# A change to a kernel

A Trainium2 kernel in Tile. Each change is traced through the code before it is run; then its result is given, and at the end why.

## The inputs

From the reference program:

~~~python
kernel_name = 'mk_gnn_ffn_d4_gnn_r32_202eb6'
~~~

The reference program's inputs, by name, type and shape:

~~~text
x: float32 [3125, 256]
src: int32 [50000]
dst: int32 [50000]
L0_gnn_W: float32 [256, 256]
L0_gnn_att_src: float32 [4, 64]
L0_gnn_att_dst: float32 [4, 64]
L0_gnn_bias: float32 [256]
L0_ffn_router_w: float32 [8, 256]
L0_ffn_w1: float32 [8, 256, 256]
L0_ffn_b1: float32 [8, 256]
L0_ffn_w2: float32 [8, 256, 256]
L0_ffn_b2: float32 [8, 256]
L1_gnn_W1: float32 [256, 256]
L1_gnn_a1_src: float32 [4, 64]
L1_gnn_a1_dst: float32 [4, 64]
L1_gnn_W2: float32 [256, 256]
L1_gnn_a2_src: float32 [1, 256]
L1_gnn_a2_dst: float32 [1, 256]
L1_ffn_U_i: float32 [256, 256]
L1_ffn_V_i: float32 [256, 256]
L1_ffn_b_i: float32 [256]
L1_ffn_U_f: float32 [256, 256]
L1_ffn_V_f: float32 [256, 256]
L1_ffn_b_f: float32 [256]
L1_ffn_U_c: float32 [256, 256]
L1_ffn_V_c: float32 [256, 256]
L1_ffn_b_c: float32 [256]
L1_ffn_U_o: float32 [256, 256]
L1_ffn_V_o: float32 [256, 256]
L1_ffn_b_o: float32 [256]
L2_gnn_W1: float32 [256, 256]
L2_gnn_b1: float32 [256]
L2_gnn_W2: float32 [256, 256]
L2_gnn_b2: float32 [256]
L2_gnn_W3: float32 [256, 256]
L2_gnn_b3: float32 [256]
L2_ffn_Wr: float32 [256, 8]
L2_ffn_br: float32 [8]
L2_ffn_ln_g: float32 [8, 256]
L2_ffn_ln_b: float32 [8, 256]
L2_ffn_W1: float32 [8, 256, 1024]
L2_ffn_b1: float32 [8, 1024]
L2_ffn_W2: float32 [8, 1024, 256]
L2_ffn_b2: float32 [8, 256]
L3_gnn_W: float32 [256, 256]
L3_ffn_Wg: float32 [256, 8]
L3_ffn_bg: float32 [8]
L3_ffn_W1: float32 [8, 256, 512]
L3_ffn_b1: float32 [8, 512]
L3_ffn_W2: float32 [8, 512, 256]
L3_ffn_b2: float32 [8, 256]
~~~

## The kernel

This version passes the check below. Parts that the changes do not touch are left out, as marked.

~~~python
from contextlib import ExitStack
import concourse.bass as bass
import concourse.tile as tile
from concourse import mybir
from concourse.ap import dram_disjoint_views
from concourse._compat import with_exitstack
from concourse.masks import make_identity
F32 = mybir.dt.float32
I32 = mybir.dt.int32
BF16 = mybir.dt.bfloat16
FP16 = mybir.dt.float16
AF = mybir.ActivationFunctionType
ALU = mybir.AluOpType
AX = mybir.AxisListType
PSUM = bass.MemoryType.PSUM
DRAM = bass.MemoryType.DRAM
P = 128
N = 3125
NT = 25
NP = NT * P
LAST = N - (NT - 1) * P
D = 256
KD = D // P
NH, HC = 4, 64
E = 8
EP, ET = 125, 400
DUMP = NP * NP
# ... lines 28 to 35 stand in the diff
ROUNDS = 5
SKIP = 20
TOL = 2.0**-16
EPS = 1e-5
NEG = -1.0e30
# ... lines 41 to 47 left out
class Net:
    def __init__(self, ctx, tc, w, out):
        self.tc, self.nc, self.w, self.out = tc, tc.nc, w, out
        nc = tc.nc
        const = ctx.enter_context(tc.tile_pool(name="const", bufs=1))
        dram = ctx.enter_context(tc.tile_pool(name="dram", bufs=1, space=DRAM))
# ... lines 54 to 56 left out
        self.ones = const.tile([P, P], F32, name="ones")
        nc.vector.memset(self.ones, 1.0)
        self.expo = const.tile([P, NT], F32, name="expo")
        nc.vector.memset(self.expo, -0.5)
        self.deg = const.tile([P, NT], F32, name="deg")
        self.real = const.tile([P, NT], F32, name="real")
# ... lines 63 to 69 stand in the diff
            out=self.after, in_=self.ones, compare_op=ALU.is_gt, fill=0.0, base=0,
            pattern=[[1, P]], channel_multiplier=-1,
        )
        self.ct = dram.tile([DUMP + P, 1], F32, name="ct")
        self.slot_views = dram_disjoint_views(self.slots, 8)
        self.result_views = dram_disjoint_views(self.results, 4)
        self.ctm = self.ct[0:DUMP, :].rearrange("(t p d) o -> p t (d o)", p=P, d=NP)
    def pool(self, ctx, name, bufs, **kw):
        if "space" not in kw:
            kw["reuse_waits"] = "tile"
        return ctx.enter_context(self.tc.tile_pool(name=name, bufs=bufs, **kw))
# ... lines 81 to 87 left out
    def load_row(self, pool, name, cols):
        t = pool.tile([P, cols], F32, name=name)
        self.nc.sync.dma_start(t, self.w[name].to_broadcast([P, cols]))
        return t
    def load_x(self):
# ... lines 93 to 95 left out
        for t0 in range(0, NT - 1, 6):
            rows = xin[t0 * P : (t0 + 6) * P, :]
            nc.sync.dma_start(self.x[:, t0 : t0 + 6, :], rows.rearrange("(t p) d -> p t d", p=P))
        nc.sync.dma_start(self.x[:LAST, NT - 1, :], xin[full:N, :])
    def store_x(self, t0, n):
        nc = self.nc
        whole = min(n, NT - 1 - t0)
        if whole > 0:
            rows = self.out[t0 * P : (t0 + whole) * P, :]
            nc.sync.dma_start(
                rows.rearrange("(t p) d -> p t d", p=P), self.x[:, t0 : t0 + whole, :]
# ... lines 107 to 123 stand in the diff
        def make(t0):
            mv = pool.tile([P, few, 2], F32, name=f"mv{t0}")
            rstd = pool.tile([P, few], F32, name=f"rstd{t0}")
            for j in range(few):
                st = pool.tile([P, 6], F32, name="bnst")
# ... lines 129 to 135 stand in the diff
                make(len(made) * few)
            mv, rstd = made[t // few]
            return mv[:, t % few, 0:1], rstd[:, t % few : t % few + 1]
        return of
    def normed(self, dst, src, stats, t):
        mean, rstd = stats(t)
        self.nc.vector.tensor_scalar(
            dst, src[:, t, :], mean, rstd, op0=ALU.subtract, op1=ALU.mult
        )
    def transposed(self, psum, dst, src):
# ... lines 146 to 150 left out
        return made.ins
    def in_line(self, turn, use, ahead=2):
        for t in range(NT + ahead):
            if t < NT:
                ins = turn(t)
            if t >= ahead:
                with self.tc.issue_after(ins):
                    use(t - ahead)
    def product(self, ps, xt, wt):
        for k in range(KD):
            self.nc.tensor.matmul(ps, xt[:, k, :], wt[:, k, :], start=(k == 0), stop=(k == KD - 1))
# ... lines 162 to 177 stand in the diff
            t = c.tile(shape, F32, name=name)
            nc.gpsimd.iota(
                t, pattern=pattern, base=0, channel_multiplier=channel,
                allow_small_or_imprecise_dtypes=True,
            )
            if to is None:
                return t
            short = to.tile(shape, FP16, name=name + "s")
            nc.vector.tensor_copy(short, t)
            return short
        starts = number("starts", [[WIN, 2 * HALF]])
# ... lines 189 to 197 stand in the diff
        below = c.tile(three, F32, name="below")
        nc.vector.tensor_tensor(
            below, pickf.unsqueeze(1).to_broadcast(three),
            starts[:EP, :].unsqueeze(2).to_broadcast(three), op=ALU.is_lt,
        )
        some = c.tile([EP, 2 * HALF], F32, name="some")
        nc.vector.tensor_reduce(some, below, AX.X, ALU.add)
        row = c.tile([HALF, 2], I32, name="row")
        first = c.tile([HALF, 2], F32, name="first")
        ps = psum.tile([P, 512], F32, name="tabp")
        for i in range(2):
            nc.tensor.matmul(
                ps[:HALF, i : i + 1], some[:, i * HALF : (i + 1) * HALF], self.ones[:EP, 0:1],
                start=True, stop=True,
            )
        nc.vector.tensor_scalar(
            first, ps[:HALF, :2], float(PICK), float(-PICK), op0=ALU.mult, op1=ALU.add
        )
# ... lines 216 to 229 stand in the diff
        low = c.tile(sides, F32, name="low")
        nc.vector.tensor_scalar(part, raw[:, :, :, 0], P - 1, None, op0=ALU.bitwise_and)
        nc.vector.tensor_copy(low, part)
        high = c.tile(sides, F32, name="high")
        nc.vector.tensor_scalar(part, raw[:, :, :, 0], 7, None, op0=ALU.logical_shift_right)
        nc.vector.tensor_copy(high, part)
        rel = c.tile(sides, F32, name="rel")
        nc.vector.tensor_copy(rel, raw[:, :, :, 1])
        for i in range(2):
            nc.vector.tensor_scalar(
                rel[:, i], rel[:, i], base[:, i : i + 1], None, op0=ALU.subtract
# ... lines 241 to 243 left out
        nc.vector.scalar_tensor_tensor(
            inside, rel, float(WIN), inside, op0=ALU.is_lt, op1=ALU.mult
        )
        key = c.tile(sides, F32, name="key")
        nc.vector.scalar_tensor_tensor(key, high, float(WIN), rel, op0=ALU.mult, op1=ALU.add)
        for t in (key, rel):
            nc.vector.scalar_tensor_tensor(t, t, 1.0, inside, op0=ALU.add, op1=ALU.mult)
# ... lines 251 to 257 stand in the diff
                    nc.tensor.transpose(
                        pt[:, j * HALF : (j + 1) * HALF], of[:, i, j * P : (j + 1) * P],
                        self.ident[:HALF, :HALF],
                    )
                nc.scalar.copy(
                    to[:, i * HALF : (i + 1) * HALF, :],
# ... lines 264 to 300 stand in the diff
            pr = psum.tile([P, 512], F32, name="tp")
            for j in range(n):
                nc.tensor.transpose(
                    pr[:, j * P : (j + 1) * P],
# ... lines 305 to 313 stand in the diff
            out = self.pool(ctx, "tabout", 2)
            keys = NT * WIN
            few, two = 8, 2
            block = 3 * P // WIN
            for w0 in range(0, 2 * HALF, block):
                n = min(block, 2 * HALF - w0)
                cols = out.tile([P, NT, block * WIN], F32, name="cols")
                for w in range(w0, w0 + n):
                    if w % few == 0:
                        four = [P, few // two, P, two * TILES]
                        lo = lows.tile(four, BF16, name="lo")
                        of = self.lowt[:, w : w + few, :]
                        nc.vector.tensor_tensor(
                            lo, of.rearrange("p (q two) j -> p q (two j)", two=two).unsqueeze(2)
                            .to_broadcast(four),
                            self.keys6.unsqueeze(1).to_broadcast(four), op=ALU.is_equal,
                        )
                    if w % two == 0:
                        four = [P, two, keys, TILES]
                        hi = hot.tile(four, BF16, name="hi")
                        nc.vector.tensor_tensor(
                            hi, self.keyt[:, w : w + two, :].unsqueeze(2).to_broadcast(four),
                            self.keys3.unsqueeze(1).to_broadcast(four), op=ALU.is_equal,
                        )
                    pa = acc.tile([P, 512], F32, name="pa")
                    for j in range(TILES):
                        nc.tensor.matmul(
                            pa[:, :keys], lo[:, w % few // two, :, w % two * TILES + j],
                            hi[:, w % two, :, j],
                            start=(j == 0), stop=(j == TILES - 1),
                        )
                    nc.scalar.copy(
# ... lines 346 to 351 stand in the diff
    def table_again(self):
        again = self.nc.values_load(self.left[0:1, 0:1], min_val=0, max_val=EP * ET)
        with self.tc.If(again > 0):
            self.zero_table()
            self.build_table()
    def zero_table(self):
        nc = self.nc
        with ExitStack() as ctx:
            z = self.pool(ctx, "zero", 1).tile([P, NP], F32, name="z")
# ... lines 361 to 364 left out
    def build_table(self):
        nc = self.nc
        with ExitStack() as ctx:
            c = self.pool(ctx, "edges", 1)
            wk = self.pool(ctx, "edgework", 3)
            psum = self.pool(ctx, "edgepsum", 4, space=PSUM)
            si = c.tile([EP, ET], I32, name="si")
            di = c.tile([EP, ET], I32, name="di")
            nc.sync.dma_start(si, self.w["src"].rearrange("(p t) -> p t", t=ET))
            nc.sync.dma_start(di, self.w["dst"].rearrange("(p t) -> p t", t=ET))
            before = c.tile([P, P], F32, name="before")
            nc.gpsimd.affine_select(
                out=before, in_=self.ones, compare_op=ALU.is_gt, fill=0.0, base=0,
                pattern=[[-1, P]], channel_multiplier=1,
            )
            dump = c.tile([P, 1], F32, name="dump")
            nc.gpsimd.iota(
                dump, pattern=[[0, 1]], base=DUMP, channel_multiplier=1,
# ... lines 383 to 395 left out
            for t0 in range(0, ET, 4):
                four = slice(t0, t0 + 4)
# ... lines 398 to 410 left out
                if (t0 + 4) % block == 0:
                    b = slice(t0 + 4 - block, t0 + 4)
                    first = wk.tile([EP, block], F32, name="first")
# ... lines 414 to 418 left out
            for t in range(ET):
                nc.gpsimd.indirect_dma_start(
                    out=self.ct,
                    out_offset=bass.IndirectOffsetOnAxis(ap=idx[:, t : t + 1], axis=0),
                    in_=cnt[:, t : t + 1],
                    in_offset=None,
                    compute_op=ALU.add,
                )
    def degrees(self, ctx, c, wk, di):
        nc = self.nc
        psum = self.pool(ctx, "degpsum", 1, space=PSUM)
        iota = c.tile([P, P], F32, name="iota")
        nc.gpsimd.iota(
            iota, pattern=[[1, P]], base=0, channel_multiplier=0,
# ... lines 433 to 443 left out
        pd = psum.tile([P, 512], F32, name="pd")
        eight = 8
        for t0 in range(0, ET, eight):
            hot = []
            for part, size in zip(parts, (NT, P)):
                three = [EP, eight, size]
                to = wk.tile(three, BF16, name=f"hot{size}")
# ... lines 451 to 475 left out
    def attention_weights(self, pool, name, att, nh):
# ... lines 477 to 479 left out
        for i, a in enumerate(att):
            row = self.load_row(pool, a, D)
# ... lines 482 to 495 left out
    def prepare(self, pool, psum, name, nh, hv):
# ... lines 497 to 507 left out
        pm = psum.tile([P, 512], F32, name="tp")
# ... lines 509 to 522 left out
        for t0, n in spans(5):
# ... lines 524 to 529 left out
    def sweep(self, ctx, name, nh, psum, source, target, begin, step, finish):
# ... lines 531 to 548 left out
        for i, (t0, n) in enumerate(chunks):
# ... lines 550 to 552 left out
            for s in range(NT):
                v = []
                for h in range(nh):
                    if h % two == 0:
                        pair = vpool.tile([P, two, wide * P], F32, name="v")
                    to = pair[:, h % two, :w]
# ... lines 559 to 574 left out
    def missed(self, pool, psum, name, den, need):
# ... lines 576 to 583 left out
        pc = psum.tile([P, 512], F32, name="tp")
        nc.tensor.matmul(pc[:1, :1], count, self.ones[:, 0:1], start=True, stop=True)
        return pc[:1, :1]
    def attend4(self, ctx, name, psum, hv, loops, need, done, ready=None):
        nc = self.nc
        nh = NH
        one = self.pool(ctx, name + "one", 1)
# ... lines 591 to 601 left out
        def step(acc, s, v):
            first, last, w = s == 0, s == NT - 1, v[0].shape[-1]
# ... lines 604 to 615 left out
        def finish(t0, n, acc):
            raw = one.tile([P, 3, 512], F32, name="raw")
# ... lines 618 to 620 left out
            def sums():
                pd = psum.tile([P, 4, P], F32, name="tp")
                for j in range(n):
                    nc.tensor.transpose(pd[:, j, :], raw[:, 2, j * P : (j + 1) * P], self.ident)
                den = dens[:, t0 : t0 + n, :]
                if loops:
                    nc.vector.tensor_add(den, pd[:, :n, ::32], owns[:, t0 : t0 + n, :])
                else:
                    nc.vector.tensor_copy(den, pd[:, :n, ::32])
                nc.vector.tensor_scalar(inv[:, :n, :], den, 1e-37, None, op0=ALU.max)
                nc.vector.reciprocal(inv[:, :n, :], inv[:, :n, :])
            def rows(j):
# ... lines 633 to 648 left out
            pieces = [sums]
# ... lines 650 to 659 left out
    def attend1(self, ctx, name, psum, hv, need, done):
        nc = self.nc
        one = self.pool(ctx, name + "one", 1)
# ... lines 663 to 686 left out
    def gnn0(self, experts):
        nc, x = self.nc, self.x
        with ExitStack() as ctx:
# ... lines 690 to 693 left out
            bad = c.tile([1, 1], I32, name="g0bad")
            with ExitStack() as inner:
                early = inner.enter_context(ExitStack())
                keep = self.pool(inner, "tab", 1)
                pc = self.pool(early, "g0proj", 1)
                self.load_x()
                wt = self.attention_weights(
                    pc, "L0_gnn_W", [f"L0_gnn_att_{side}" for side in ("src", "dst")], NH
                )
                work = self.pool(early, "tabwork", 1)
# ... lines 704 to 710 stand in the diff
                    xn = pw.tile([P, D], F32, name="xn")
                    self.normed(xn, x, stats, t)
                    xts[t] = pw.tile([P, KD, P], F32, name="xt")
                    xts["normed"] = nc.vector.scalar_tensor_tensor(
                        x[:, t, :], x[:, t, :], -1.0, xn, op0=ALU.add, op1=ALU.add
# ... lines 716 to 725 stand in the diff
            def done(t, num, inv):
                rows = wk.tile([P, NH, HC], F32, name="rows")
                for h in range(NH):
                    nc.scalar.mul(rows[:, h, :], num[:, h, :], inv[:, h : h + 1])
                r = rows.rearrange("p h c -> p (h c)")
# ... lines 731 to 738 left out
            with ExitStack() as inner:
                psum = self.pool(inner, "g0aps", 2, space=PSUM)
                missed = self.attend4(inner, "g0a", psum, hv, True, self.real, done, experts.front)
                nc.vector.tensor_copy(bad, missed)
                experts.plan(self.pool(inner, "g0plan", 1))
            again = nc.values_load(bad[0:1, 0:1], min_val=0, max_val=P * NT * NH)
        with self.tc.If(again > 0):
            self.load_x()
            self.gnn0_general()
            with ExitStack() as ctx:
                psum = self.pool(ctx, "g0againps", 2, space=PSUM)
                experts.begin(ctx)
                for t0, n in spans(4):
                    for piece in experts.front(psum, t0, n):
                        piece()
                experts.plan(self.pool(ctx, "g0plan2", 1))
    def gnn1(self):
# ... lines 756 to 758 left out
        with ExitStack() as ctx:
# ... lines 760 to 768 left out
            with ExitStack() as first:
# ... lines 770 to 772 left out
                with ExitStack() as inner, self.tc.using_default_side("right"):
                    pc = self.pool(inner, "g1proj", 1)
# ... lines 775 to 780 left out
                    xts = {}
                    def turn(t):
                        xn = pw.tile([P, D], F32, name="xn")
                        self.normed(xn, x, stats, t)
                        xts[t] = pw.tile([P, KD, P], F32, name="xt")
# ... lines 786 to 788 left out
                def between(t, num, inv):
                    rows = wk.tile([P, NH, HC], F32, name="rows")
# ... lines 791 to 821 left out
        for a, to in ((att[0], a_src), (att[1], a_dst)):
# ... lines 823 to 829 left out
    def attend(self, ctx, name, nh, loops, hv, scores, done):
# ... lines 831 to 835 left out
        one = self.pool(ctx, name + "one", 1)
        two = self.pool(ctx, name + "two", 2)
        accp = self.pool(ctx, name + "acc", 1, space=PSUM)
        psum = self.pool(ctx, name + "ps", 3, space=PSUM)
        for t0, n in spans(wide):
# ... lines 841 to 904 left out
            raw = one.tile([HC + 1, NH, cw], F32, name="raw")
            for h in range(NH):
                nc.scalar.copy(raw[:, h, :w], acc[h][: HC + 1, :w])
            for j in range(n):
# ... lines 909 to 917 left out
                rows = two.tile([P, NH, HC], F32, name="rows")
# ... lines 919 to 927 left out
    def gnn0_general(self):
        nc, x = self.nc, self.x
        with ExitStack() as ctx:
# ... lines 931 to 934 left out
            with ExitStack() as inner:
                pc = self.pool(inner, "gen_g0proj", 1)
# ... lines 937 to 958 left out
    def gnn1_general(self):
        nc, x = self.nc, self.x
        with ExitStack() as ctx:
# ... lines 962 to 966 left out
            with ExitStack() as first:
                c1 = self.pool(first, "gen_g1const1", 1)
                hv1, scores1 = self.layer_tiles(c1, "gen_g1a", NH)
                with ExitStack() as inner:
                    pc = self.pool(inner, "gen_g1proj", 1)
# ... lines 972 to 998 left out
        for t0, n in spans(wide):
# ... lines 1000 to 1017 left out
        for t0, n in spans(wide):
# ... lines 1019 to 1032 left out
    def gcn(self, name, weights, biases, loops, experts):
        nc, x = self.nc, self.x
        with ExitStack() as ctx:
# ... lines 1036 to 1053 left out
            else:
                experts.open_weights(0)
                experts.open_weights(1)
                some = c.tile([P, NT], F32, name="some")
# ... lines 1058 to 1063 left out
            xts = {}
            def turn(t):
                xn = wk.tile([P, D], F32, name="xn")
                self.normed(xn, x, stats, t)
                xts[t] = wk.tile([P, KD, P], F32, name="xt")
# ... lines 1069 to 1078 left out
            for i in range(len(weights) - 1):
                after = (other, last)[i].tile([P, NT, D], F32, name="hs")
# ... lines 1081 to 1105 left out
    def recurrence(self):
        nc, x = self.nc, self.x
        Q, R, NG = 4, 32, 3
        J = D // Q
        W = NG * J
        G, L = GROUPS, CHUNK
        T = G * R * L
        with ExitStack() as ctx:
# ... lines 1114 to 1117 left out
            for q in range(Q):
                row = self.w["lstm_b"][:, q].rearrange("o g j -> o (g j)")
# ... lines 1120 to 1130 left out
            ends = c.tile([P, 2, G, J], F32, name="ends")
# ... lines 1132 to 1160 left out
            with ExitStack() as inner:
# ... lines 1162 to 1173 left out
                def round_(begin=0):
                    first = wk.tile([P, 2, J], F32, name="first")
# ... lines 1176 to 1187 left out
                    def carried(g):
                        to = wk.tile([P, J], F32, name=f"hc{g}")
# ... lines 1190 to 1195 left out
                    for s in range(begin, L):
                        for g in range(G):
# ... lines 1198 to 1215 left out
                            made = nc.vector.scalar_tensor_tensor(
# ... lines 1217 to 1248 left out
                nc.vector.tensor_reduce(count, moved, AX.XYZ, ALU.add)
                pc = pst.tile([P, 512], F32, name="pc")
                nc.tensor.matmul(pc[:1, :1], count, self.ones[:, 0:1], start=True, stop=True)
                nc.vector.tensor_copy(bad, pc[:1, :1])
            moved_any = nc.values_load(bad[0:1, 0:1], min_val=0, max_val=2 * G * J * P)
            with self.tc.If(moved_any > 0):
                with ExitStack() as inner:
                    wk = self.pool(inner, "lwork2", 3)
                    psum = [self.pool(inner, f"lps2{g}", 2, space=PSUM) for g in range(G)]
                    with self.tc.For_i(0, G * R - ROUNDS + 1, 1):
                        round_()
            with ExitStack() as inner:
                hall = self.pool(inner, "lall", 1).tile([P, KD, NP], F32, name="hall")
                nc.gpsimd.memset(hall[:, :, T:], 0.0)
                for k in range(KD):
                    nc.vector.tensor_scalar(
                        hall[:, k, :T].rearrange("p (b g s) -> p g s b", g=G, s=L),
                        hist[:, :, :, k, :], 0.5, None, op0=ALU.mult,
                    )
                psum = self.pool(inner, "loutps", 4, space=PSUM)
# ... lines 1269 to 1274 left out
                    xs = x[:, t, :].rearrange("p (q k r) -> p k q r", k=KD, r=R)
                    nc.vector.tensor_add(
                        xs, xs, po[:, :D].rearrange("p (k q r) -> p k q r", k=KD, r=R)
                    )
# ... lines 1279 to 1290 stand in the diff
        self.b2 = net.load(c, b2, [E, D])
        self.params = net.w[name + "_params"]
        three = [P, NT, E]
        self.logits = c.tile(three, F32, name="logits")
        self.sel = c.tile(three, F32, name="sel")
        self.pos = c.tile(three, F32, name="pos")
        self.slotf = c.tile([P, NT, 2], F32, name="slotf")
        self.sloti = c.tile([P, NT, 2], I32, name="sloti")
# ... lines 1299 to 1305 stand in the diff
        nc.gpsimd.iota(
            self.place, pattern=[[0, 1]], base=0, channel_multiplier=1,
            allow_small_or_imprecise_dtypes=True,
        )
        self.rows_to = c.tile([P, NT, 2], F32, name="rowsto")
        nc.gpsimd.iota(
            self.rows_to, pattern=[[2 * P, NT], [1, 2]], base=0, channel_multiplier=2,
            allow_small_or_imprecise_dtypes=True,
        )
        self.share = c.tile([P, NT, 2], F32, name="share")
# ... lines 1316 to 1321 stand in the diff
            nc.vector.memset(self.earlier[:, e, 0:e], 1.0)
    def begin(self, ctx):
        self.wk = self.net.pool(ctx, self.name + "front", 2)
        self.big = self.net.pool(ctx, self.name + "frontrows", 4 // self.few)
        self.nc.vector.tensor_copy(self.upto, self.first)
    def open_weights(self, which):
        nc, size = self.nc, 2 * self.hid
        with self.tc.using_default_side("right"):
            pool = self.net.pool(self.ctx, self.name + f"w{which}", 1)
            t = self.mats[which] = pool.tile([P, E * size], F32, name="w")
# ... lines 1332 to 1338 left out
    def normalized(self, src, dsts):
        nc, n = self.nc, len(src)
        mv = self.wk.tile([P, self.few, 2], F32, name="mv")
# ... lines 1342 to 1345 left out
        rstd = self.wk.tile([P, self.few], F32, name="rstd")
        nc.vector.tensor_scalar(rstd[:, :n], mv[:, :n, 1], EPS, None, op0=ALU.add)
        nc.gpsimd.tensor_tensor(rstd[:, :n], rstd[:, :n], self.net.expo[:, :n], op=ALU.pow)
        for j, x in enumerate(src):
            nc.vector.tensor_scalar(
                dsts[j], x, mv[:, j, 0:1], rstd[:, j : j + 1], op0=ALU.subtract, op1=ALU.mult
            )
    def front(self, psum, t0, n):
        nc, net, wk, x = self.nc, self.net, self.wk, self.net.x
        few = self.few
# ... lines 1356 to 1358 left out
        def norm():
            rows = got["rows"] = self.big.tile([P, few, 2, D + 1], F32, name="rows")
            to = [rows[:, j, 0, :D] for j in range(n)]
# ... lines 1362 to 1375 left out
        def route():
# ... lines 1377 to 1380 left out
            three, four = [P, n, E], [P, n, E, E]
# ... lines 1382 to 1388 left out
            tied = self.big.tile([P, few, E, E], F32, name="tied")[:, :n]
            ahead = self.big.tile([P, few, E, E], F32, name="ahead")[:, :n]
            nc.vector.tensor_tensor(tied, other, mine, op=ALU.is_equal)
            nc.vector.tensor_mul(tied, tied, self.earlier.unsqueeze(1).to_broadcast(four))
            nc.vector.tensor_tensor(ahead, other, mine, op=ALU.is_gt)
            nc.vector.tensor_add(ahead, ahead, tied)
            nc.vector.tensor_reduce(sel, ahead, AX.X, ALU.add)
            nc.vector.tensor_scalar(sel, sel, 2.0, None, op0=ALU.is_lt)
            if t0 + n == NT:
                nc.vector.tensor_mul(sel, sel, net.real[:, ts].unsqueeze(2).to_broadcast(three))
        def place():
# ... lines 1400 to 1403 left out
            nc.tensor.matmul(pr[:, :w], net.after, flat, start=True, stop=True)
            nc.tensor.matmul(pr[:, w : 2 * w], net.ones, flat, start=True, stop=True)
            for j in range(n):
                nc.vector.tensor_add(pos[:, j, :], pr[:, j * E : (j + 1) * E], self.upto)
                nc.vector.tensor_add(
                    self.upto, self.upto, pr[:, w + j * E : w + (j + 1) * E]
                )
            far = float(2**17)
            slots = self.slotf[:, ts, :]
            q = wk.tile([P, few, E], F32, name="q")[:, :n]
            nc.vector.scalar_tensor_tensor(q, pos, -far, sel, op0=ALU.add, op1=ALU.mult)
            nc.vector.tensor_reduce(slots[:, :, 0], q, AX.X, ALU.min)
            nc.vector.tensor_scalar(slots[:, :, 0], slots[:, :, 0], far, None, op0=ALU.add)
            q = wk.tile([P, few, E], F32, name="q")[:, :n]
            nc.vector.tensor_mul(q, pos, sel)
# ... lines 1419 to 1424 stand in the diff
            for r in range(2):
                nc.gpsimd.indirect_dma_start(
                    out=net.slot_views[(2 * t + r) % len(net.slot_views)],
                    out_offset=bass.IndirectOffsetOnAxis(ap=self.sloti[:m, t, r : r + 1], axis=0),
# ... lines 1429 to 1434 stand in the diff
        count = pool.tile([P, E], F32, name="count")
        nc.vector.tensor_sub(count, self.upto, self.first)
        whole = pool.tile([P, E], I32, name="whole")
        nc.vector.tensor_scalar(whole, count, float(P - 1), None, op0=ALU.add)
# ... lines 1439 to 1446 left out
        number = pool.tile([P, SLOTS], F32, name="number")
        nc.gpsimd.iota(
            number, pattern=[[1, SLOTS]], base=0, channel_multiplier=0,
            allow_small_or_imprecise_dtypes=True,
        )
        experts = pool.tile([P, E], F32, name="experts")
        nc.gpsimd.iota(
            experts, pattern=[[1, E]], base=0, channel_multiplier=0,
# ... lines 1455 to 1457 left out
        nc.vector.tensor_tensor(
            past, number.unsqueeze(2).to_broadcast(three),
            last.unsqueeze(1).to_broadcast(three), op=ALU.is_ge,
        )
        expert = pool.tile([P, SLOTS], F32, name="expert")
        nc.vector.tensor_reduce(expert, past, AX.X, ALU.add)
        nc.vector.tensor_mul(past, past, tiles.unsqueeze(1).to_broadcast(three))
        start = pool.tile([P, SLOTS], F32, name="start")
        nc.vector.tensor_reduce(start, past, AX.X, ALU.add)
        nc.vector.tensor_tensor(
            past, expert.unsqueeze(2).to_broadcast(three),
            experts.unsqueeze(1).to_broadcast(three), op=ALU.is_equal,
        )
        nc.vector.tensor_mul(past, past, count.unsqueeze(1).to_broadcast(three))
        left = pool.tile([P, SLOTS], F32, name="left")
        nc.vector.tensor_reduce(left, past, AX.X, ALU.add)
        nc.vector.tensor_sub(start, number, start)
        nc.vector.scalar_tensor_tensor(
            left, start, float(-P), left, op0=ALU.mult, op1=ALU.add
        )
        nc.vector.tensor_scalar(self.valid, left, self.place, None, op0=ALU.is_gt)
        nc.gpsimd.iota(
            self.result_rows, pattern=[[P, SLOTS]], base=2 * NP, channel_multiplier=1,
            allow_small_or_imprecise_dtypes=True,
        )
        regs = self.regs
        nc.vector.scalar_tensor_tensor(
            start, expert, float(E), start, op0=ALU.is_lt, op1=ALU.mult
        )
        nc.vector.tensor_scalar(expert, expert, float(E - 1), None, op0=ALU.min)
        nc.vector.tensor_copy(regs[:, :, 0], expert[0:1, :])
        nc.vector.tensor_scalar(
            regs[:, :, 1], expert[0:1, :], float(2 * self.hid), None, op0=ALU.mult
# ... lines 1491 to 1500 stand in the diff
        three = [P, NT, E]
        comb = self.sel
        if self.weighted:
            col = pool.tile([P, NT], F32, name="col")
            nc.vector.tensor_reduce(col, self.logits, AX.X, ALU.max)
            pr = pool.tile(three, F32, name="pr")
            nc.vector.tensor_sub(pr, self.logits, col.unsqueeze(2).to_broadcast(three))
            nc.scalar.activation(pr, pr, AF.Exp)
            nc.vector.tensor_mul(comb, comb, pr)
            nc.vector.tensor_reduce(col, comb, AX.X, ALU.add)
            nc.vector.tensor_scalar(col, col, 1e-37, None, op0=ALU.max)
            nc.vector.reciprocal(col, col)
            nc.vector.tensor_mul(comb, comb, col.unsqueeze(2).to_broadcast(three))
        share = self.share
        for r in range(2):
            mine = pool.tile(three, F32, name="mine")
            nc.vector.tensor_tensor(
                mine, self.pos, self.slotf[:, :, r : r + 1].to_broadcast(three), op=ALU.is_equal
            )
            nc.vector.tensor_mul(mine, mine, comb)
            nc.vector.tensor_reduce(share[:, :, r], mine, AX.X, ALU.add)
# ... lines 1522 to 1524 left out
    def run(self, planned=False):
        nc, net, tc, x = self.nc, self.net, self.tc, self.net.x
# ... lines 1527 to 1530 left out
        with ExitStack() as ctx:
            if self.mats[1] is None:
# ... lines 1533 to 1535 left out
            w1, w2 = self.mats
# ... lines 1537 to 1539 left out
            wk = net.pool(inner, self.name + "work", 2)
            psum = net.pool(inner, self.name + "ps", 2, space=PSUM)
            psh = net.pool(inner, self.name + "psh", 3, space=PSUM)
            pst = net.pool(inner, self.name + "pst", 2, space=PSUM)
            psy = net.pool(inner, self.name + "psy", 1, space=PSUM)
            state = {}
            def load(i):
                e = nc.values_load(
                    self.regs[0:1, i, 0:1], SP_ONLY, min_val=0, max_val=E - 1,
# ... lines 1549 to 1555 stand in the diff
                nc.sync.dma_start(rows, net.slots[bass.ds(at, P), :])
                par = xp.tile([P, pcols], F32, name="par")
                nc.sync.dma_start(
                    par, self.params[bass.ds(e, 1), :, :].rearrange("e p c -> (e p) c")
                )
                state[i] = {"rows": rows, "par": par}
            def turn(i):
# ... lines 1563 to 1565 left out
                for k in range(KD):
                    nc.tensor.transpose(
                        pt[:, k * P : (k + 1) * P], st["rows"][:, k * P : (k + 1) * P], net.ident
# ... lines 1569 to 1578 left out
                to = st["to"] = wk.tile([P, 1], I32, name="to")
                mine = self.result_rows[:, i : i + 1]
                nc.vector.copy_predicated(mine, self.valid[:, i : i + 1], st["rows"][:, D : D + 1])
                nc.vector.tensor_copy(to, mine)
            def expand(i):
                st = state[i]
                off = nc.values_load(
                    self.regs[0:1, i, 1:2], PE_ONLY, min_val=0, max_val=(E - 1) * 2 * hid,
                    skip_runtime_bounds_check_because="clamped on the chip",
# ... lines 1588 to 1613 left out
            def shrink(i):
                st = state.pop(i)
                py = psy.tile([P, 512], F32, name="py")
# ... lines 1617 to 1623 left out
                nc.gpsimd.indirect_dma_start(
                    out=net.result_views[i % len(net.result_views)],
                    out_offset=bass.IndirectOffsetOnAxis(ap=st["to"], axis=0),
# ... lines 1627 to 1644 left out
            for t0, n in spans(3):
                got = rp.tile([P, 3, 2, D], F32, name="got")
                full = min(n, NT - 1 - t0)
                if full:
                    nc.sync.dma_start(
                        got[:, :full],
                        net.results[2 * t0 * P : 2 * (t0 + full) * P, :].rearrange(
# ... lines 1652 to 1654 left out
                if t0 + n == NT:
                    nc.sync.dma_start(
                        got[:LAST, n - 1],
                        net.results[2 * (NT - 1) * P : 2 * N, :].rearrange(
# ... lines 1659 to 1661 left out
                for j in range(n):
                    t = t0 + j
                    m = P if t < NT - 1 else LAST
                    for r in range(2):
                        nc.vector.scalar_tensor_tensor(
                            x[:m, t, :], got[:m, j, r, :], share[:m, t, r : r + 1], x[:m, t, :],
                            op0=ALU.mult, op1=ALU.add,
                        )
                if self.store:
                    net.store_x(t0, n)
@with_exitstack
def gnn_ffn_kernel(ctx: ExitStack, tc: tile.TileContext, w, out: bass.AP):
    net = Net(ctx, tc, w, out)
# ... lines 1675 to 1681 stand in the diff
    net.gnn1()
    net.recurrence()
    with ExitStack() as part:
        f2 = Experts(
            net, part, "f2", 1024, "L2_ffn_Wr", "L2_ffn_W1", "L2_ffn_b1", "L2_ffn_W2", "L2_ffn_b2",
# ... lines 1687 to 1699 left out
def laid_out(inputs):
# ... lines 1701 to 1724 left out
    for part, to in (("U", "lstm_u"), ("V", "lstm_v"), ("b", "lstm_b")):
        gate = [a[f"L1_ffn_{part}_{g}"].reshape(-1, *quarters) for g in gates]
        a[to] = np.stack(gate, axis=2)
    edges = np.stack([a["src"], a["dst"]], axis=1)
# ... lines 1729 to 1748 left out
~~~

## The check

Each version is built for the chip and then run in the instruction-level simulator with its race detector on. The run must end, and the outputs must be finite and agree with the reference within bounds. A version can fail by a data race, a semaphore race, a deadlock, NaN or inf, wrong values, a read of memory that it has not written, or a refusal by the build. The simulator fills memory that was never written with NaN and refuses most reads of bytes that still belong to an earlier tile. Tile gives a tile its slot at its first write; tiles of one tag take their slots in the order in which the code first writes them, while other ready work may be reordered; a deadlock over slots is found when the kernel is built.

## Change 1, to the kernel above

~~~diff
--- before.py
+++ after.py
@@ -28,8 +28,10 @@
 GRP = 5
 WIN, HALF = 16, 100
 CAP, RUN, PICK = 384, 32, 25
-RUNS = EP * ET // RUN + 1
 TILES = CAP // P
+RUNS = EP * ET // RUN + 1 + (TILES - 1) * (P // RUN)
+TAIL = 5
+EACH = NP + TAIL * P
 SLOTS = (2 * N + E * (P - 1)) // P
 PE_ONLY, SP_ONLY = (mybir.EngineType.PE,), (mybir.EngineType.SP,)
 GROUPS, CHUNK = 2, 49
@@ -63,7 +65,7 @@
         nc.vector.memset(self.real, 1.0)
         nc.vector.tensor_reduce(self.real[:, NT - 1 :], self.ident[:, 0:LAST], AX.X, ALU.add)
         self.stash = dram.tile([P, NT * D], F32, name="stash")
-        self.slots = dram.tile([E * NP, D + 1], F32, name="slots")
+        self.slots = dram.tile([E * EACH, D + 1], F32, name="slots")
         self.results = dram.tile([2 * NP + SLOTS * P, D], F32, name="results")
         self.after = const.tile([P, P], F32, name="after")
         nc.gpsimd.affine_select(
@@ -107,17 +109,6 @@
             )
         if t0 + n == NT:
             nc.sync.dma_start(self.out[(NT - 1) * P : N, :], self.x[:LAST, NT - 1, :])
-    def clear_slots(self, pool):
-        nc = self.nc
-        z = pool.tile([P, D + 1], F32, name="z")
-        nc.vector.memset(z, 0.0)
-        nc.sync.dma_start(self.results[2 * NP : 2 * NP + P, :], z[:, :D])
-        many, pieces = E * NP // P, 8
-        rows = self.slots.rearrange("(p s r) d -> p s r d", p=P, s=pieces)
-        for s in range(pieces):
-            nc.sync.dma_start(
-                rows[:, s], z.unsqueeze(1).to_broadcast([P, many // pieces, D + 1])
-            )
     def norm_stats(self, pool, src):
         nc, few = self.nc, 5
         made = []
@@ -129,7 +120,9 @@
                 nc.vector.bn_stats(st, src[:, t0 + j, :])
                 nc.vector.bn_aggr(mv[:, j, :], st)
             nc.vector.tensor_scalar(rstd, mv[:, :, 1], EPS, None, op0=ALU.add)
-            nc.gpsimd.tensor_tensor(rstd, rstd, self.expo[:, :few], op=ALU.pow)
+            self.last_pow = nc.gpsimd.tensor_tensor(
+                rstd, rstd, self.expo[:, :few], op=ALU.pow
+            ).ins
             made.append((mv, rstd))
         def of(t):
             while len(made) * few < min(t + 3, NT):
@@ -162,16 +155,15 @@
     def edges_by_window(self, ctx, c, keep):
         nc = self.nc
         psum = self.pool(ctx, "tabps", 2, space=PSUM)
-        one = self.pool(ctx, "tabdeg", 1, space=PSUM)
         dram = self.pool(ctx, "tabdram", 1, space=DRAM)
         edges = self.w["edges"]
         picks = c.tile([EP, ET // PICK], I32, name="picks")
         nc.sync.dma_start(
             picks, self.w["dst"].rearrange("(p c s) -> p c s", c=ET // PICK, s=PICK)[:, :, 0]
         )
-        runs = dram.tile([RUNS, 2 * CAP], I32, name="runs")
+        runs = dram.tile([RUNS, 2 * P], I32, name="runs")
         nc.sync.dma_start(
-            runs, bass.AP(edges.tensor, edges.offset, [[2 * RUN, RUNS], [1, 2 * CAP]])
+            runs, bass.AP(edges.tensor, edges.offset, [[2 * RUN, RUNS], [1, 2 * P]])
         )
         def number(name, pattern, rows=P, to=None, channel=0):
             shape = [rows] + [size for step, size in pattern]
@@ -189,9 +181,9 @@
         base = number("base", [[WIN * HALF, 2]], HALF, channel=WIN)
         self.keys3 = number("keys3", [[1, NT * WIN], [0, TILES]], to=keep)
         self.keys6 = number("keys6", [[1, P], [0, 2 * TILES]], to=keep)
-        rows32 = number("rows32", [[1, 2 * WIN], [0, 2 * TILES]], to=c)
-        ones16 = c.tile([P, 1], BF16, name="ones16")
-        nc.vector.memset(ones16, 1.0)
+        self.rows32 = number("rows32", [[1, 2 * WIN], [0, 2 * TILES]], to=keep)
+        self.ones16 = keep.tile([P, 1], BF16, name="ones16")
+        nc.vector.memset(self.ones16, 1.0)
         pickf = c.tile([EP, ET // PICK], F32, name="pickf")
         nc.vector.tensor_copy(pickf, picks)
         three = [EP, 2 * HALF, ET // PICK]
@@ -216,14 +208,26 @@
         nc.vector.tensor_scalar(first, first, 0.0, None, op0=ALU.max)
         nc.vector.tensor_copy(row, first)
         nc.vector.tensor_scalar(row, row, RUN.bit_length() - 1, None, op0=ALU.logical_shift_right)
+        rows = c.tile([HALF, 2, TILES], I32, name="rows")
+        for j in range(TILES):
+            nc.vector.tensor_scalar(
+                rows[:, :, j], row, float(j * P // RUN), None, op0=ALU.add
+            )
+        return runs, rows, base, psum
+    def edges_by_column(self, c, keep, after, runs, rows, base, psum):
+        nc = self.nc
         raw = c.tile([HALF, 2, CAP, 2], I32, name="raw")
-        for i in range(2):
-            nc.gpsimd.indirect_dma_start(
-                out=raw[:, i].rearrange("p e c -> p (e c)"), out_offset=None, in_=runs,
-                in_offset=bass.IndirectOffsetOnAxis(ap=row[:, i : i + 1], axis=0),
-            )
-        return raw, base, rows32, ones16, psum, one
-    def edges_by_column(self, c, keep, raw, base, rows32, ones16, psum, one):
+        with self.tc.issue_after(self.last_pow):
+            for i in range(2):
+                for j in range(TILES):
+                    nc.gpsimd.indirect_dma_start(
+                        out=raw[:, i, j * P : (j + 1) * P].rearrange("p e c -> p (e c)"),
+                        out_offset=None, in_=runs,
+                        in_offset=bass.IndirectOffsetOnAxis(ap=rows[:, i, j : j + 1], axis=0),
+                    )
+        with self.tc.issue_after(after):
+            self.numbers_by_column(c, keep, raw, base, psum)
+    def numbers_by_column(self, c, keep, raw, base, psum):
         nc = self.nc
         sides = [HALF, 2, CAP]
         part = c.tile(sides, I32, name="part")
@@ -251,7 +255,7 @@
             nc.vector.tensor_scalar(t, t, -1.0, None, op0=ALU.add)
         turned = []
         for name, of in (("relt", rel), ("lowt", low), ("keyt", key)):
-            to = (keep if name != "relt" else c).tile([P, 2 * HALF, TILES], FP16, name=name)
+            to = keep.tile([P, 2 * HALF, TILES], FP16, name=name)
             for i in range(2):
                 pt = psum.tile([P, 512], F32, name="tabp")
                 for j in range(TILES):
@@ -264,37 +268,43 @@
                     pt[:, : TILES * HALF].rearrange("p (j w) -> p w j", w=HALF),
                 )
             turned.append(to)
-        relt, self.lowt, self.keyt = turned
+        self.relt, self.lowt, self.keyt = turned
+    def count_degrees(self, ctx, c):
+        nc = self.nc
+        relt = self.relt
+        one = self.pool(ctx, "tabdeg", 1, space=PSUM)
+        self.left = c.tile([1, 1], I32, name="left")
         odd = relt.rearrange("p (q two) j -> p q two j", two=2)[:, :, 1, :]
         out = c.tile([P, HALF, TILES], FP16, name="outside")
         nc.vector.tensor_scalar(out, odd, 0.0, float(WIN), op0=ALU.is_ge, op1=ALU.mult)
         nc.vector.tensor_add(odd, odd, out)
         pd = one.tile([P, 512], F32, name="pd")
-        quarter = HALF // 4
+        quarter = HALF // 10
         four = [P, quarter, 2 * WIN, 2 * TILES]
         pairs = relt.rearrange("p (q two) j -> p q (two j)", two=2)
-        for q0 in range(0, HALF, quarter):
+        def some(q0):
             hot = c.tile(four, BF16, name=f"same{q0 // quarter % 2}")
             nc.vector.tensor_tensor(
                 hot, pairs[:, q0 : q0 + quarter].unsqueeze(2).to_broadcast(four),
-                rows32.unsqueeze(1).to_broadcast(four), op=ALU.is_equal,
+                self.rows32.unsqueeze(1).to_broadcast(four), op=ALU.is_equal,
             )
             for q in range(q0, q0 + quarter):
                 t, r = divmod(q, 4)
                 for j in range(2 * TILES):
                     nc.tensor.matmul(
-                        pd[r * 32 : (r + 1) * 32, t : t + 1], hot[:, q - q0, :, j], ones16,
+                        pd[r * 32 : (r + 1) * 32, t : t + 1], hot[:, q - q0, :, j], self.ones16,
                         start=(j == 0), stop=(j == 2 * TILES - 1), tile_position=(0, r * 32),
                     )
-        nc.vector.tensor_scalar(self.deg, pd[:, :NT], 1.0, None, op0=ALU.add)
-        matched = c.tile([P, 1], F32, name="matched")
-        nc.vector.tensor_reduce(matched, pd[:, :NT], AX.X, ALU.add)
-        pm = psum.tile([P, 512], F32, name="tabp")
-        nc.tensor.matmul(pm[:1, :1], matched, self.ones[:, 0:1], start=True, stop=True)
-        self.left = keep.tile([1, 1], I32, name="left")
-        nc.vector.tensor_scalar(
-            self.left, pm[:1, :1], -1.0, float(EP * ET), op0=ALU.mult, op1=ALU.add
-        )
+        def sums():
+            nc.vector.tensor_scalar(self.deg, pd[:, :NT], 1.0, None, op0=ALU.add)
+            matched = c.tile([P, 1], F32, name="matched")
+            nc.vector.tensor_reduce(matched, pd[:, :NT], AX.X, ALU.add)
+            pm = one.tile([P, 512], F32, name="pm")
+            nc.tensor.matmul(pm[:1, :1], matched, self.ones[:, 0:1], start=True, stop=True)
+            nc.vector.tensor_scalar(
+                self.left, pm[:1, :1], -1.0, float(EP * ET), op0=ALU.mult, op1=ALU.add
+            )
+        return [lambda q0=q0: some(q0) for q0 in range(0, HALF, quarter)] + [sums]
     def on_all_partitions(self, to, col, psum):
         nc = self.nc
         for t0, n in spans(4):
@@ -305,9 +315,10 @@
                     col[:, t0 + j : t0 + j + 1].to_broadcast([P, P]), self.ident,
                 )
             nc.scalar.copy(to[:, t0 * P : (t0 + n) * P], pr[:, : n * P])
-    def table(self):
+    def table(self, keep):
         nc = self.nc
         with ExitStack() as ctx:
+            others = self.count_degrees(ctx, keep)
             acc = self.pool(ctx, "tabacc", 4, space=PSUM)
             lows = self.pool(ctx, "tablow", 2)
             hot = self.pool(ctx, "tabhot", 3)
@@ -346,6 +357,8 @@
                         cols[:, :, (w - w0) * WIN : (w - w0 + 1) * WIN],
                         pa[:, :keys].rearrange("p (t d) -> p t d", d=WIN),
                     )
+                    if others and w % 16 == 15:
+                        others.pop(0)()
                 nc.sync.dma_start(
                     self.ctm[:, :, w0 * WIN : (w0 + n) * WIN], cols[:, :, : n * WIN]
                 )
@@ -704,7 +717,7 @@
                 edges = self.edges_by_window(inner, work, keep)
                 pw = self.pool(early, "g0projwork", 4)
                 psum = self.pool(early, "g0projps", 4, space=PSUM)
-                self.clear_slots(pc)
+                nc.sync.dma_start(self.results[2 * NP : 2 * NP + P, :], experts.z[:, :D])
                 stats = self.norm_stats(pc, x)
                 xts = {}
                 def turn(t):
@@ -716,10 +729,9 @@
                     ).ins
                     return self.transposed(psum, xts[t], xn)
                 self.in_line(turn, lambda t: self.values(psum, xts[t], wt, hv, t))
-                with self.tc.issue_after(xts["normed"]):
-                    self.edges_by_column(work, keep, *edges)
+                self.edges_by_column(work, keep, xts["normed"], *edges)
                 early.close()
-                self.table()
+                self.table(keep)
             self.table_again()
             experts.begin(ctx)
             experts.open_weights(0)
@@ -1279,12 +1291,12 @@
 class Experts:
     def __init__(self, net, ctx, name, hid, router, w1, b1, w2, b2, bias=None, gain=None,
                  shift=None, keep_tokens=False, weighted=True, store=False,
-                 few=2):
+                 few=2, clears=False):
         self.net, self.nc, self.tc, self.name, self.hid = net, net.nc, net.tc, name, hid
         self.names = (w1, w2)
         self.own, self.keep, self.weighted, self.store = gain is not None, keep_tokens, weighted, store
         nc = self.nc
-        self.ctx, self.few, self.mats = ctx, few, [None, None]
+        self.ctx, self.few, self.mats, self.clears = ctx, few, [None, None], clears
         c = self.c = net.pool(ctx, name + "const", 1)
         self.router = net.load_matrix(c, router, E)
         self.bias = net.load_row(c, bias, E) if bias else None
@@ -1299,7 +1311,7 @@
         self.first = c.tile([P, E], F32, name="first")
         self.upto = c.tile([P, E], F32, name="upto")
         nc.gpsimd.iota(
-            self.first, pattern=[[NP, E]], base=0, channel_multiplier=0,
+            self.first, pattern=[[EACH, E]], base=0, channel_multiplier=0,
             allow_small_or_imprecise_dtypes=True,
         )
         self.place = c.tile([P, 1], F32, name="place")
@@ -1316,6 +1328,9 @@
         self.valid = c.tile([P, SLOTS], I32, name="valid")
         self.result_rows = c.tile([P, SLOTS], F32, name="resultrows")
         self.regs = c.tile([1, SLOTS, 4], I32, name="regs")
+        if clears:
+            self.z = c.tile([P, D + 1], F32, name="z")
+            nc.vector.memset(self.z, 0.0)
         self.earlier = c.tile([P, E, E], F32, name="earlier")
         nc.vector.memset(self.earlier, 0.0)
         for e in range(1, E):
@@ -1419,6 +1434,18 @@
             nc.vector.tensor_reduce(slots[:, :, 1], q, AX.X, ALU.max)
             nc.vector.tensor_copy(self.sloti[:, ts, :], slots)
             nc.vector.tensor_copy(got["rows"][:, :n, :, D], self.rows_to[:, ts, :])
+        def clear():
+            ends = wk.tile([1, E], I32, name="ends")
+            nc.vector.tensor_copy(ends, self.upto[0:1, :])
+            for e in range(E):
+                at = nc.values_load(
+                    ends[0:1, e : e + 1], SP_ONLY, min_val=0, max_val=E * EACH - TAIL * P,
+                    skip_runtime_bounds_check_because="counted on the chip",
+                )
+                nc.sync.dma_start(
+                    net.slots[bass.ds(at, TAIL * P), :].rearrange("(p r) d -> p r d", p=P),
+                    self.z.unsqueeze(1).to_broadcast([P, TAIL, D + 1]),
+                )
         def send(j):
             t = t0 + j
             m = P if t < NT - 1 else LAST
@@ -1429,6 +1456,8 @@
                     in_=got["rows"][:m, j, r, :], in_offset=None,
                 )
         pieces = [norm] + [lambda j=j: turn(j) for j in range(n)] + [route, place]
+        if self.clears and t0 + n < NT <= t0 + n + few:
+            pieces.append(clear)
         return pieces + [lambda j=j: send(j) for j in range(n)]
     def schedule(self, pool):
         nc = self.nc
@@ -1491,10 +1520,10 @@
         )
         nc.vector.tensor_scalar(start, start, float(P), None, op0=ALU.mult)
         nc.vector.scalar_tensor_tensor(
-            start, expert, float(NP), start, op0=ALU.mult, op1=ALU.add
+            start, expert, float(EACH), start, op0=ALU.mult, op1=ALU.add
         )
         nc.vector.tensor_scalar(
-            regs[:, :, 2], start[0:1, :], float(E * NP - P), None, op0=ALU.min
+            regs[:, :, 2], start[0:1, :], float(E * EACH - P), None, op0=ALU.min
         )
     def weights(self, pool):
         nc = self.nc
@@ -1549,7 +1578,7 @@
                     skip_runtime_bounds_check_because="clamped on the chip",
                 )
                 at = nc.values_load(
-                    self.regs[0:1, i, 2:3], SP_ONLY, min_val=0, max_val=E * NP - P,
+                    self.regs[0:1, i, 2:3], SP_ONLY, min_val=0, max_val=E * EACH - P,
                     skip_runtime_bounds_check_because="clamped on the chip",
                 )
                 rows = xp.tile([P, D + 1], F32, name="slots")
@@ -1675,7 +1704,7 @@
     with ExitStack() as part:
         f0 = Experts(
             net, part, "f0", 256, "L0_ffn_router_w", "L0_ffn_w1", "L0_ffn_b1", "L0_ffn_w2",
-            "L0_ffn_b2", keep_tokens=True, few=4,
+            "L0_ffn_b2", keep_tokens=True, few=4, clears=True,
         )
         net.gnn0(f0)
         f0.run(planned=True)
~~~

### Trace

1. Hunks in order.
 - Constants: RUNS, TAIL=5, EACH=NP+TAIL*P; DRAM `slots` grows to E*EACH rows.
 - `clear_slots` removed (it zeroed all of `slots` and one block of `results`).
 - `norm_stats` records `self.last_pow`.
 - `runs` rows narrow from 2*CAP to 2*P; `rows` [HALF,2,TILES] I32 is new; six indirect gathers replace two.
 - `rows32`, `ones16`, `relt` move to `keep`; the degree count moves into `table` as 11 pieces; PSUM pool `tabdeg` now holds `pd` and `pm`.
 - `experts.z` feeds the `results` block; new `clear` piece; NP becomes EACH in `first`, `schedule` and `load`; f0 gets `clears=True`.

2. Run table bounds. EP*ET=50000, 50000//32=1562, TILES=3, P//RUN=4, so RUNS=1562+1+8=1571. The last element of the source AP is 1570*64+256=100736. The earlier form ended at 1562*64+768=100736, the same end, so `edges` is not overrun. `first` is at most 50000-25=49975, shifted by 5 to 1561; plus 8 gives 1569, below 1571. Row r+4j starts at edge 32(r+4j)=32r+128j, so the three gathers of 128 edges join into the same 384 edges. Closed.

3. Gather operands. `raw[:, i, j*P:(j+1)*P]` is 256 contiguous int32 per partition, matching a 256-element row of `runs`. The offset is a [100,1] int32 column of `rows`, filled for j=0,1,2 by a VectorE add on small integers, exact in fp32. The return tuple `runs, rows, base, psum` matches `edges_by_column(work, keep, xts["normed"], *edges)`.

4. Does `issue_after(self.last_pow)` close a cycle? `of` makes statistics for five tiles at a time; by the end of `in_line` all five groups exist and `last_pow` is the last one on GpSimd. That pow depends on `x` and `bn_stats`, not on `raw`. The conversion instructions follow the last `normed` on VectorE and wait for `raw`. Every edge goes forward. No cycle.

5. Degree pieces. quarter=10, q0=0,10,...,90: ten pieces plus `sums`=11. The trigger `w % 16 == 15` fires at w=15,31,...,191, twelve times; `if others` guards the twelfth. `sums` runs at w=175, so `deg` and `left` are written before `table_again`. Trips: q=0 gives t=0,r=0; q=10 gives t=2,r=2; q=99 gives t=24,r=3, so all 25 columns and four quadrants are filled. Every group of six matmuls finishes before the next opens in program order. A `start` clears the bits of bank × quadrant, as the Trainium skill's PSUM page says, but closed groups need only their data. The interleaved `pa` groups are in other banks. `same0` at q0=20 reuses the slot of q0=0, whose readers are already issued.

6. PSUM total in `table`: `tabps` 2, `tabdeg` with tags `pd` and `pm` at one buffer each 2, `tabacc` 4, which is 8 of 8 banks. The projection pool of 4 belongs to `early`, closed before. During projection the total is 2+4. It fits, provided that left-out lines 690-693 open no PSUM pool; the printed code reads `c` and `wk` from there. `pm` is written and read on partition 0, column 0 only.

7. SBUF in `keep`: `same0/1` are 10*32*6*2=3840 bytes each, `relt` 1200, `outside` 600, `rows32` 384, about 9.9 KB more. The table pools take 12288 (`lo`) + 14400 (`hi`) + 76800 (`cols`) = 103488 bytes. With x at 25600 and `hv` of similar size there is visible room below about 208 KiB. The projection phase loses two 9600-byte tiles from `work`. Closed as far as the printed lines allow.

8. Lifetimes: `relt`, `rows32`, `ones16` are read after `early.close()`, but they now lie in `keep`, opened in `inner`. `left` is read by `table_again` after `inner` ends; its tile comes from the same `tab` pool as before, and its write precedes.

9. `clear`: when does it run? few=4. For chunks of four, t0+n=24 gives 24<25<=28, true; t0+n=20 gives 25<=24, false. It follows `place`, so `upto` counts this chunk's tokens. For other ascending chunkings ending within four tiles, at least one chunk qualifies; a repeated clear starts at a later `upto` and cannot erase rows below it. The chunk order in `sweep` is left out (531-548).

10. Is the zeroed range enough for f0? At most four tiles follow, adding at most 512 rows to one expert, and rounding up to 128 adds at most 127: 639<640. For expert e the end is at most e*3840+3072+640=e*3840+3712, inside its 3840. The largest start is 7*3840+3072=29952, within max_val 30720-640=30080. `far`=131072 remains above 30720.

11. Who orders the clear against the sends? Sends go on GpSimd through `slot_views`, the clear on SP through `net.slots`. DMAs from different queues are unordered without a completion wait, per the Trainium skill's DMA page. Later sends write rows just cleared, so a missing wait would lose tokens. The disjointness is declared among the views; the base tensor overlaps each of them, and the `load` read of `net.slots` must wait for sends through that same relation. Tile supplies the waits. `z` is memset in `__init__` before use, and `ends` is copied from `upto` before the SP register loads.

12. `clear` operands: destination [128,5,257] from 640 rows; source `z` with a zero-step middle dimension, a legal repeated source. `results` rows 2*NP.. read the same `z`, 256 columns.

13. Does f2 read rows that nothing wrote? Its `Experts` has `clears` false in the diff, and the full zeroing is gone. For each expert, f0 leaves rows 0 to its `upto` at the clear + 640 written. The mean load is 6250/8=781, of which about 704 precede the clear, so the bound is near 704+640=1344. Exceeding it takes an expert chosen by about 44% of tokens in f2, against the mean of 25%. Nothing printed forces or rules out such skew. Idle slots use expert 7's first tile, always covered by the 640 rows. This stays a data-dependent risk, not a shown fault.

14. The `If(again>0)` path calls `begin`, which resets `upto`, and `front` over `spans(4)`, which issues the clear at t0=20 again. Sound.

15. Weighing. No certain fault appears: index ends agree exactly, banks reach 8 of 8, the tail of 640 exceeds the need of 639, and all 11 pieces are issued. The riskiest new access is the register-addressed zero store into `net.slots` before the last sends, closed by the tracked overlap between the base and its views. The leading residual risk is f2's pad rows under strong load skew, which would meet never-written NaN. The forecast is that the version passes.

Verdict before the run: it passes the check (chance of passing: 73 in 100).

### Result

The version produced NaN or inf.

~~~text
NonfiniteError: slots_75 has 26471 nan elements, 80.46875%
~~~

## Trying a fix

Step 13 found it: `clears` is false for f2. The 26471 NaN elements are 103 rows of 257 in one 128-row read of the DRAM tile `slots`. f0's own pad rows are covered by its 640-row clear, so the failing read is likely f2's. Each later front must clear its own pad rows.

~~~diff
--- before.py
+++ after.py
@@ -68,4 +68,5 @@
         self.slots = dram.tile([E * EACH, D + 1], F32, name="slots")
         self.results = dram.tile([2 * NP + SLOTS * P, D], F32, name="results")
+        self.zeros = dram.tile([P, D + 1], F32, name="zeros")
         self.after = const.tile([P, P], F32, name="after")
         nc.gpsimd.affine_select(
@@ -719,4 +720,5 @@
                 psum = self.pool(early, "g0projps", 4, space=PSUM)
                 nc.sync.dma_start(self.results[2 * NP : 2 * NP + P, :], experts.z[:, :D])
+                nc.sync.dma_start(self.zeros[:, :], experts.z)
                 stats = self.norm_stats(pc, x)
                 xts = {}
@@ -1445,5 +1447,5 @@
                 nc.sync.dma_start(
                     net.slots[bass.ds(at, TAIL * P), :].rearrange("(p r) d -> p r d", p=P),
-                    self.z.unsqueeze(1).to_broadcast([P, TAIL, D + 1]),
+                    net.zeros[:, :].unsqueeze(1).to_broadcast([P, TAIL, D + 1]),
                 )
         def send(j):
@@ -1457,5 +1459,5 @@
                 )
         pieces = [norm] + [lambda j=j: turn(j) for j in range(n)] + [route, place]
-        if self.clears and t0 + n < NT <= t0 + n + few:
+        if t0 + n < NT <= t0 + n + few:
             pieces.append(clear)
         return pieces + [lambda j=j: send(j) for j in range(n)]
~~~

With `few` 2, the front ending at tile 24 clears 640 rows per expert; one remaining tile and padding need at most 255. The DRAM `zeros` tile spares f2 another 1028 bytes per partition; only two small `ends` buffers are added. The remaining risks are the left-out caller's handling of one extra piece, SBUF room, and the DRAM-to-DRAM broadcast. Existing overlap tracking should order clears and sends, so passing is more likely than not. Chance of passing: 77 in 100.

The patched version passed the check.

The run confirms that clearing in later layers removes the NaN; it was not run on a chip, and the DRAM source was not tested apart. The patch cures the fault. "Each later front must" is too strong: clearing past the final `upto` before `load` would also do. The chunk end at 24 and f2's `few` guess at left-out lines. `self.clears` is now unread.

## Why change 1 failed

The check supplies the rule: the simulator fills memory that was never written with NaN, and `load` fetches whole 128-row tiles whatever the count. Before the change, `clear_slots` wrote all `E * NP` rows once, so no layer's routing mattered.

On a chip (not run) those rows hold leftover bits. Finite ones end in the dump rows from `2 * NP`. Whether NaN bits would spread through the PE transpose is left open here.

The trace in hindsight. Step 13 reached the right rows and then discounted them: "Nothing printed forces or rules out such skew." It took the mean load of 781 as f0's load for every expert, giving a bound near 1344. The bound belongs to each expert separately: one that f0 rarely chooses has a bound only a little above 640, below the mean load of f2. Two independent routers need only disagree about one expert.

Its 44% is also slightly high. Against a bound of 1344, a count of 1281, 41% of 3125 tokens, already rounds up to 1408.

Step 15 then ranked the clear against the sends as the riskiest access. Step 11 asserted, without a printed line, that overlap between `net.slots` and its views is tracked. The patched version keeps that arrangement and passed the simulator.

To carry over. When a full clear of a buffer shared by several layers becomes a partial clear sized by one layer's data, check for each later user that every padded row it reads is written, using the smallest bound an expert can have rather than the mean load.
